# A change to a kernel

A Trainium2 kernel in raw Bass. Each change is traced through the code before it is run; then its result is given, and at the end why.

## The inputs

From the reference program:

~~~python
kernel_name = 'mk_conv_preact_d2_conv_nchw256_7bfb95'
~~~

The reference program's inputs, by name, type and shape:

~~~text
x: float32 [4, 256, 64, 64]
L0_conv_gamma: float32 [256]
L0_conv_beta: float32 [256]
L0_conv_w_qkv: float32 [384, 256]
L0_conv_w_out: float32 [256, 128]
L0_conv_b_out: float32 [256]
L1_conv_w_off: float32 [18, 256, 3, 3]
L1_conv_b_off: float32 [18]
L1_conv_w: float32 [256, 256, 3, 3]
L1_conv_b: float32 [256]
L1_conv_gn_w: float32 [256]
L1_conv_gn_b: float32 [256]
~~~

## The kernel

This version passes the check below. Parts that the changes do not touch are left out, as marked.

~~~python
import concourse.bass as bass
from concourse import mybir
from contextlib import ExitStack
F32 = mybir.dt.float32
F16 = mybir.dt.float16
I32 = mybir.dt.int32
U32 = mybir.dt.uint32
RMAX = bass.bass_isa.ReduceOp.max
ACT = mybir.ActivationFunctionType
ALU = mybir.AluOpType
AX = mybir.AxisListType
B, C, H, W = 4, 256, 64, 64
P = 128
CC = C // P
N = H * W
NC = 512
CHUNKS = N // NC
HEADS, DH = 4, 32
HID = HEADS * DH
SCALE = DH ** -0.5
JT = N // P
K, TAPS = 3, 9
HP, WP = H + 2, W + 2
EPS = 1e-5
GROUP = C // 32
TILES = N // P
LEAD = WP + 1
PTILES = HP * WP // P
PGROUPS = [4] * (PTILES // 4) + [PTILES % 4]
OFFS = 2 * TAPS
CT = NC // P
SUBS = 2
STEPS = SUBS * TAPS
ST = CT // SUBS
MAX_UNITS = CT * HEADS * CHUNKS
LIFT = 2.0 ** 11
ONE = 2.0 ** 15
ROWS = 3 * DH + 3
RING = 3
SUMG = 2
NCORN = 6
NEG_AT = JT - HEADS
SLOTS = STEPS + 2
FROM = 2
SLOT_OF = {FROM + v * (JT - 2 - FROM) // SLOTS: v for v in range(SLOTS)}
def max_plan(conv):
    plan, left = [0] * JT, MAX_UNITS
    for jt in range(FROM, NEG_AT):
        plan[jt] = min(left, (5 if jt in SLOT_OF else 5) if conv else 5)
        left -= plan[jt]
    assert left == 0
    return plan
def build(nc, x, gamma, beta, wqkvT, woutT, bout, woffT, boff, wcT, bconv, gnw, gnb,
# ... lines 54 to 56 left out
    qkp = nc.dram_tensor("qk_parts", (2, 2, HID, N), F16).ap()
    x1s = nc.dram_tensor("x1_scratch", (B, P, CC, N), F32).ap()
    ys = nc.dram_tensor("y_scratch", (P, CC, N), F32).ap()
    tab = nc.dram_tensor("corner_table", (LEAD + HP * WP, 4 * C), F32).ap()
    ctx = ExitStack()
    with ctx:
        def sb(name, shape, dt=F32):
            return ctx.enter_context(nc.sbuf_tensor(name, shape, dt))
# ... lines 65 to 68 left out
        ones = sb("ones", [P, DH])
# ... lines 70 to 78 left out
        kst = kk[:, 0:HEADS * N].rearrange("p (h j) -> p h j", h=HEADS)
# ... lines 80 to 87 left out
        qc = sb("qc", [P, HEADS, NC], F16)
        pflat = [sb(f"probs{i}", [P, HEADS * NC])[:, :] for i in range(2)] + [quarter[0]]
        probs = [t.rearrange("p (h n) -> p h n", h=HEADS) for t in pflat]
        psums = [t.rearrange("p (h n) -> p h n", h=HEADS) for t in quarter[1:3]]
        parts = [sb(f"parts{i}", [P, 2, NC], F16) for i in range(4)]
# ... lines 93 to 122 left out
        ps = ctx.enter_context(nc.psum_tensor("ps", [P, 8, NC], F32))
        banks = [ps[:, i, :] for i in range(8)]
        S, MX = banks[0:2], banks[2:4]
        PV, SUM, VT, Y = banks[4:8]
        WIDE = [ps[:, 2 * i:2 * i + 2, :].rearrange("p b n -> p (b n)") for i in range(3)]
        VB = banks[6:8]
        sems = []
        def sem(name):
            s = ctx.enter_context(nc.semaphore(name))
            sems.append(s)
            return s
# ... lines 134 to 147 left out
        mx_full, mx_read, neg_ready = sem("mx_full"), sem("mx_read"), sem("neg_ready")
        s_full, exp_done, p_used = (sem(n) for n in ("s_full", "exp_done", "p_used"))
        attn_ready, proj_full, x1_ready = sem("attn_ready"), sem("proj_full"), sem("x1_ready")
        idx_ready, w_ready, blend_chain = sem("idx_ready"), sem("w_ready"), sem("blend_chain")
        sum_used, offT_read = sem("sum_used"), sem("offT_read")
        gathered = [sem(f"gathered{i}") for i in range(NCORN)]
        p_added, first_corner = sem("p_added"), sem("first_corner")
        blended, vt_full, vt_sb, conv_done, y_ready = (
            sem(n) for n in ("blended", "vt_full", "vt_sb", "conv_done", "y_ready"))
# ... lines 157 to 161 left out
        def clear():
            nc.gpsimd.dma_reset(range(gathered[0].num, gathered[-1].num + 1))
            nc.gpsimd.sem_clear(range(sems[0].num, sems[-1].num + 1))
            nc.all_engine_barrier()
        def linker(dve):
            n = [0]
            def link(ins):
                n[0] += 1
                ins.then_inc(chain, 1)
                dve.wait_ge(chain, n[0])
            return link
        def dve_moments(link, stats):
            for c in range(CC):
                link(nc.vector.bn_aggr(mv[:, c, :], stats[:, c, :, :].rearrange("p a s -> p (a s)")))
            link(nc.vector.tensor_tensor(mom[:, 1, :], mv[:, :, 0], mv[:, :, 0], ALU.mult))
            link(nc.vector.tensor_tensor(mom[:, 1, :], mom[:, 1, :], mv[:, :, 1], ALU.add))
            nc.vector.tensor_copy(mom[:, 0, :], mv[:, :, 0]).then_inc(mom_ready, 1)
        def pe_group_means(pe, n):
            pe.wait_ge(mom_ready, n)
            nc.tensor.matmul(VT[:, 0:2 * CC], gmean[:, :], mom[:, :, :].rearrange("p s c -> p (s c)"),
                             start=True, stop=True).then_inc(grp_ready, 1)
        def act_root(act, n):
            act.wait_ge(root_in, n)
            nc.scalar.activation(sm[:, 1, :], sm[:, 0, :], ACT.Sqrt).then_inc(root_out, 1)
        def dve_rsqrt(dve, link, out_ap, n):
            dve.wait_ge(root_out, n)
            link(nc.vector.reciprocal(sm[:, 2, :], sm[:, 1, :]))
            link(nc.vector.tensor_tensor(sm[:, 3, :], sm[:, 2, :], sm[:, 2, :], ALU.mult))
            link(nc.vector.tensor_tensor(sm[:, 3, :], sm[:, 3, :], sm[:, 0, :], ALU.mult))
            link(nc.vector.tensor_scalar(sm[:, 3, :], sm[:, 3, :], -0.5, 1.5, ALU.mult, ALU.add))
            link(nc.vector.tensor_tensor(out_ap, sm[:, 3, :], sm[:, 2, :], ALU.mult))
        def dve_group_var(dve, link, n):
            dve.wait_ge(grp_ready, n)
            link(nc.vector.tensor_copy(gm[:, :, :].rearrange("p s c -> p (s c)"), VT[:, 0:2 * CC]))
            link(nc.vector.tensor_tensor(sm[:, 4, :], gm[:, 0, :], gm[:, 0, :], ALU.mult))
            link(nc.vector.tensor_tensor(sm[:, 5, :], gm[:, 1, :], sm[:, 4, :], ALU.subtract))
            nc.vector.tensor_scalar(sm[:, 0, :], sm[:, 5, :], EPS, None, ALU.add).then_inc(root_in, 1)
        def dve_affine(link, dst, rate, weight, bias, done):
            if weight is not None:
                link(nc.vector.tensor_tensor(dst[:, 0, :], rate, weight, ALU.mult))
            link(nc.vector.tensor_tensor(sm[:, 7, :], gm[:, 0, :], dst[:, 0, :], ALU.mult))
            if bias is None:
                nc.vector.tensor_scalar(dst[:, 1, :], sm[:, 7, :], -1.0, None, ALU.mult).then_inc(done, 1)
            else:
                nc.vector.tensor_tensor(dst[:, 1, :], bias, sm[:, 7, :], ALU.subtract).then_inc(done, 1)
        with nc.Block() as block:
            @block.sync
            def _(sp):
                loads = [(ident[:, :], ident_c), (gmean[:, :], gmean_c), (allmean[:, :], all_c),
                         (base[:, :, :], base_c), (wqkv[:, :, :], wqkvT), (wout[:, :], woutT),
                         (wc[:, :, :], wcT)]
                loads += [(vecs[:, i, :], v) for i, v in enumerate((gamma, beta, bout, bconv, gnw, gnb))]
                for dst, src in loads:
                    sp.dma_start(dst, src).then_inc(loaded, 16)
                sp.wait_ge(ones_set, 3)
                sp.dma_start(woff[:, :, 0:OFFS], woffT).then_inc(loaded, 16)
                for t in range(4):
                    sp.dma_start(v_boff[DH * t:DH * t + OFFS, :], boff).then_inc(loaded, 16)
                n = 16 * (len(loads) + 5)
                sp.wait_ge(ring_zero, 1)
                rows = LEAD + HP * WP - PTILES * P
                sp.dma_start(tab[PTILES * P:LEAD + HP * WP, :], corners[0][0:rows, :]).then_inc(stored[0], 16)
                sp.dma_start(tab[0:LEAD, :], corners[0][0:LEAD, :]).then_inc(stored[0], 16)
                sp.wait_ge(stored[0], 32)
                sp.wait_ge(loaded, n)
            @block.gpsimd
            def _(pool):
                nc.gpsimd.memset(ones[:, :], 1.0).then_inc(ones_set, 1)
                nc.gpsimd.memset(woff[:, :, :], 0.0).then_inc(ones_set, 1)
                nc.gpsimd.memset(v_boff[:, :], 0.0).then_inc(ones_set, 1)
                nc.gpsimd.memset(corners[0][:, :], 0.0).then_inc(ring_zero, 1)
            @block.vector
            def _(dve):
                dve.wait_ge(loaded, 16 * 18)
                nc.vector.tensor_copy(identh[:, :], ident[:, :]).then_inc(chain, 1)
        clear()
        def load_q(sp, n):
            cols = bass.ds(n * NC, NC)
            for r, part in enumerate((0, 0, 1)):
                sp.dma_start(qn[DH * r:DH * (r + 1), :, :],
                             qkp[0, part, :, cols].rearrange("(h c) j -> c h j", h=HEADS)).then_inc(q_loaded, 16)
        def pe_max(pe, u, MX=MX):
            t, h, j = u // (HEADS * CHUNKS), u // CHUNKS % HEADS, u % CHUNKS
            if u >= len(MX):
                pe.wait_ge(mx_read, u - len(MX) + 1)
            nc.tensor.matmul(MX[u % len(MX)], qn[0:3 * DH, h, t * P:(t + 1) * P], kst[0:3 * DH, h, j * NC:(j + 1) * NC],
                             start=True, stop=True).then_inc(mx_full, 1)
        def dve_max(dve, u, MX=MX):
            dve.wait_ge(mx_full, u + 1)
            nc.vector.reduce_max(mx[:, u // CHUNKS, u % CHUNKS:u % CHUNKS + 1], MX[u % len(MX)],
                                 AX.X).then_inc(mx_read, 1)
        def dve_neg(dve, link, units, per_row):
            dve.wait_ge(mx_read, units)
            link(nc.vector.reduce_max(neg[:, :], mx[:, :, 0:per_row], AX.X))
            link(nc.vector.tensor_scalar(neg[:, :], neg[:, :], -1.0 / ONE, None, ALU.mult))
            link(nc.vector.tensor_copy(negp[:, :, 0], neg[:, :]))
            link(nc.vector.tensor_tensor(neg2[:, :], neg[:, :], negp[:, :, 0], ALU.subtract))
            link(nc.vector.tensor_copy(negp[:, :, 1], neg2[:, :]))
            nc.vector.tensor_tensor(negp[:, :, 2], neg2[:, :], negp[:, :, 1], ALU.subtract).then_inc(neg_ready, 1)
        def pe_neg(pe, h, units):
            if h == 0:
                pe.wait_ge(neg_ready, 1)
            if h >= 2:
                pe.wait_ge(mx_read, units + h - 1)
            for t in range(CT):
                ins = nc.tensor.matmul(MX[h % 2][3 * DH:ROWS, t * P:(t + 1) * P], negp[:, t * HEADS + h, :],
                                       identh[:, :], start=True, stop=True, tile_position=(0, 3 * DH))
            ins.then_inc(mx_full, 1)
        def dve_neg_rows(dve, h, units):
            dve.wait_ge(mx_full, units + h + 1)
            nc.vector.tensor_copy(qn[3 * DH:ROWS, h, :], MX[h % 2][3 * DH:ROWS, :]).then_inc(mx_read, 1)
        def dve_take_q(dve):
            nc.vector.tensor_copy(qc[0:ROWS, :, :], qn[0:ROWS, :, :])
        PAIRS = CHUNKS // 2
        PUNITS = CT * HEADS * PAIRS
        VUNITS = JT // 4
        def first_max(b, fb):
            with nc.Block() as block:
                @block.sync
                def _(sp):
                    if fb is not None:
                        finish_loads(sp, fb)
                @block.tensor
                def _(pe):
                    if fb is not None:
                        pe_group_means(pe, 1)
                    if b is not None:
                        for u in range(PUNITS):
                            th, j = divmod(u, PAIRS)
                            t, h = divmod(th, HEADS)
                            if u >= 3:
                                pe.wait_ge(mx_read, u - 2)
                            for i in range(2):
                                cols = slice((2 * j + i) * NC, (2 * j + i + 1) * NC)
                                ins = nc.tensor.matmul(WIDE[u % 3][:, i * NC:(i + 1) * NC],
                                                       qn[0:3 * DH, h, t * P:(t + 1) * P], kst[0:3 * DH, h, cols],
                                                       start=True, stop=True)
                            ins.then_inc(mx_full, 1)
                        for h in range(HEADS):
                            pe_neg(pe, h, PUNITS)
                @block.scalar
                def _(act):
                    if fb is not None:
                        act_root(act, 1)
                        act.wait_ge(aff_ready, 1)
                        for i in range(CHUNKS):
                            finish_act(act, i)
                @block.vector
                def _(dve):
                    link = linker(dve)
                    if fb is not None:
                        dve_moments(link, st)
                        dve_group_var(dve, link, 1)
                        dve_rsqrt(dve, link, sm[:, 6, :], 1)
                        dve_affine(link, aff, sm[:, 6, :], v_gnw, v_gnb, aff_ready)
                    if b is not None:
                        for u in range(PUNITS):
                            dve.wait_ge(mx_full, u + 1)
                            nc.vector.reduce_max(mx[:, u // PAIRS, u % PAIRS:u % PAIRS + 1], WIDE[u % 3], AX.X)\
                                .then_inc(mx_read, 1)
                            if fb is not None and u % 8 == 7:
                                finish_dve(dve, u // 8)
                        dve_neg(dve, link, PUNITS, PAIRS)
                        for h in range(HEADS):
                            dve_neg_rows(dve, h, PUNITS)
                        dve.wait_ge(mx_read, PUNITS + HEADS)
                        dve_take_q(dve)
                    else:
                        for n in range(CHUNKS):
                            finish_dve(dve, n)
            clear()
        fbufs = [t.rearrange("p (a c n) -> p a c n", a=2, c=CC) for t in pflat[0:2]]
        def finish_loads(sp, b):
            def load(n):
                if n >= 2:
                    sp.wait_ge(stored[n % 2], 16 * (n // 2))
                cols = slice(n * NC, (n + 1) * NC)
                sp.dma_start(fbufs[n % 2][:, 0, :, :], ys[:, :, cols]).then_inc(in_loaded[n % 2], 16)
                sp.dma_start(fbufs[n % 2][:, 1, :, :], x1s[b, :, :, cols]).then_inc(in_loaded[n % 2], 16)
            load(0)
            for n in range(CHUNKS):
                if n + 1 < CHUNKS:
                    load(n + 1)
                sp.wait_ge(out_ready[n % 2], CC * (n // 2 + 1))
                sp.dma_start(ov[b, :, :, n * NC:(n + 1) * NC], fbufs[n % 2][:, 0, :, :]).then_inc(stored[n % 2], 16)
            for i in range(2):
                sp.wait_ge(stored[i], 16 * CHUNKS // 2)
        def finish_act(act, n):
            act.wait_ge(in_loaded[n % 2], 32 * (n // 2 + 1))
            for c in range(CC):
                nc.scalar.activation(fbufs[n % 2][:, 1, c, :], fbufs[n % 2][:, 1, c, :], ACT.Identity,
                                     bias=aff[:, 1, c:c + 1]).then_inc(norm_act, 1)
        def finish_dve(dve, n):
            dve.wait_ge(norm_act, CC * (n + 1))
            for c in range(CC):
                y = fbufs[n % 2][:, 0, c, :]
                nc.vector.scalar_tensor_tensor(y, y, aff[:, 0, c:c + 1], fbufs[n % 2][:, 1, c, :],
                                               ALU.mult, ALU.add).then_inc(out_ready[n % 2], 1)
        def chunk(b, ic, attn, prev, nxt, conv):
            plan = max_plan(conv) if nxt else [0] * JT
            slot = SLOT_OF if conv else {}
            mx_banks = MX if conv else MX + [VT, Y]
            with nc.Block() as block:
                @block.sync
                def _(sp):
                    if prev:
                        sp.dma_start(xr[:, :, :], xv[b, :, :, bass.ds(ic * NC - NC, NC)]).then_inc(loaded, 16)
                    if nxt:
                        load_q(sp, ic + 1)
                    if prev:
                        sp.wait_ge(x1_ready, CC)
                        sp.dma_start(x1s[b, :, :, bass.ds(ic * NC - NC, NC)], xr[:, :, :]).then_inc(stored[0], 16)
                    if conv:
                        for s in range(SUBS):
                            sp.wait_ge(y_ready, CC * (s + 1))
                            sp.dma_start(ys[:, :, bass.ds(ic * NC + s * ST * P, ST * P)], yc[s][:, :, :])\
                                .then_inc(stored[1], 16)
                    if prev:
                        sp.wait_ge(stored[0], 16)
                    if nxt:
                        sp.wait_ge(q_loaded, 16 * 3)
                    if conv:
                        sp.wait_ge(stored[1], 16 * SUBS)
                @block.gpsimd
                def _(pool):
                    if conv:
                        nc.gpsimd.tensor_copy(idxc[:, :], widx[:, :, :].rearrange("p t k -> p (t k)")
                                              [:, bass.ds(ic * CT * TAPS, CT * TAPS)]).then_inc(idx_ready, 1)
                        pool.wait_ge(idx_ready, 1)
                    def gather(s):
                        for i in range(ST):
                            u = s * ST + i
                            col = (s // TAPS * ST + i) * TAPS + s % TAPS
                            if u >= NCORN:
                                pool.wait_ge(blended, u - NCORN + 1)
                            nc.gpsimd.indirect_dma_start(
                                corners[u % NCORN][:, :], None, tab,
                                bass.IndirectOffsetOnAxis(ap=idxc[:, col:col + 1].bitcast(U32), axis=0))\
                                .then_inc(gathered[u % NCORN], 16)
                    ahead = NCORN // ST
                    if conv:
                        for s in range(ahead):
                            gather(s)
                    for jt in range(JT):
                        g, r = divmod(jt, SUMG)
                        if attn and r and jt < JT - SUMG:
                            n = g * (SUMG - 1) + r - 1
                            pool.wait_ge(exp_done, HEADS * (jt + 1))
                            if r == 1 and g >= 2:
                                pool.wait_ge(sum_used, g - 1)
                            if r > 1:
                                pool.wait_ge(p_added, n)
                            left = probs[(jt - 1) % RING] if r == 1 else psums[g % 2]
                            nc.gpsimd.tensor_tensor(psums[g % 2], left, probs[jt % RING], ALU.add).then_inc(p_added, 1)
                        v = slot.get(jt)
                        if v is not None and v + ahead < STEPS:
                            gather(v + ahead)
                    if conv:
                        for i in range(NCORN):
                            pool.wait_ge(gathered[i], 16 * (ST * STEPS // NCORN))
                @block.scalar
                def _(act):
                    if conv:
                        act.wait_ge(w_ready, 1)
                    def first(s):
                        if s >= 3:
                            act.wait_ge(vt_full, s - 2)
                        for i in range(ST):
                            u = s * ST + i
                            col = (s // TAPS * ST + i) * TAPS + s % TAPS
                            act.wait_ge(gathered[u % NCORN], 16 * (u // NCORN + 1))
                            nc.scalar.activation(vpix[s % 3][:, i, :], corners[u % NCORN][:, 0:C], ACT.Copy,
                                                 scale=wcur[:, 0, col:col + 1]).then_inc(first_corner, 1)
                    def evacuate(s):
                        act.wait_ge(vt_full, s + 1)
                        if s >= 2:
                            act.wait_ge(conv_done, s - 1)
                        nc.scalar.activation(vT[s % 2][:, :, :].rearrange("p c n -> p (c n)"), VT,
                                             ACT.Copy).then_inc(vt_sb, 1)
                    def finish(sub):
                        act.wait_ge(conv_done, TAPS * (sub + 1))
                        for o in range(CC):
                            nc.scalar.activation(yc[sub][:, o, :], Y[:, o * ST * P:(o + 1) * ST * P], ACT.Identity,
                                                 bias=v_bconv[:, o:o + 1]).then_inc(y_ready, 1)
                    for jt in range(JT):
                        v = slot.get(jt)
                        for h in range(HEADS):
                            if attn:
                                u = jt * HEADS + h
                                if h == 0 and jt >= RING:
                                    g, r = divmod(jt - RING, SUMG)
                                    act.wait_ge(p_used, jt - RING + 1)
                                    act.wait_ge(p_added, g * (SUMG - 1) + max(1, r))
                                act.wait_ge(s_full, u + 1)
                                nc.scalar.activation(probs[jt % RING][:, h, :], S[u % 2], ACT.Exp,
                                                     scale=escale[:, :]).then_inc(exp_done, 1)
                            if h == 1 and v is not None:
                                if v == 0:
                                    first(0)
                                if v + 1 < STEPS:
                                    first(v + 1)
                        if v is not None:
                            if 1 <= v <= STEPS:
                                evacuate(v - 1)
                            if v == TAPS + 1:
                                finish(0)
                        if conv and jt == JT - 1:
                            finish(1)
                    if attn:
                        act.wait_ge(sum_used, JT // SUMG + 1)
                        nc.scalar.activation(rsum[:, :], SUM, ACT.Copy).then_inc(attn_ready, 1)
                @block.vector
                def _(dve):
                    link = linker(dve)
                    if conv:
                        nc.vector.tensor_copy(wcur[:, :, :], wall[:, :, :, :].rearrange("p q t k -> p q (t k)")
                                              [:, :, bass.ds(ic * CT * TAPS, CT * TAPS)]).then_inc(w_ready, 1)
                        dve.wait_ge(w_ready, 1)
                    if prev:
                        link(nc.vector.reciprocal(rsum[:, :], rsum[:, :]))
                        nc.vector.tensor_tensor(an[:, :], an[:, :], rsum[:, :], ALU.mult).then_inc(norm_dve, 1)
                    def project():
                        dve.wait_ge(loaded, 16)
                        for o in range(CC):
                            dve.wait_ge(proj_full, o + 1)
                            nc.vector.scalar_tensor_tensor(xr[:, o, :], (VT, Y)[o], v_bout[:, o:o + 1], xr[:, o, :],
                                                           ALU.add, ALU.add).then_inc(x1_ready, 1)
                        for o in range(CC):
                            dve.wait_ge(x1_ready, o + 1)
                            nc.vector.bn_stats(st1[:, o, bass.ds(ic - 1, 1), :].rearrange("p a s -> p (a s)"),
                                               xr[:, o, :])
                    def y_stats(sub):
                        dve.wait_ge(y_ready, CC * (sub + 1))
                        for o in range(CC):
                            nc.vector.bn_stats(st[:, o, bass.ds(ic * SUBS + sub, 1), :].rearrange("p a s -> p (a s)"),
                                               yc[sub][:, o, :])
                    def blend(s, q):
                        for i in range(ST):
                            u = s * ST + i
                            col = (s // TAPS * ST + i) * TAPS + s % TAPS
                            v = vpix[s % 3][:, i, :]
                            if q == 1:
                                dve.wait_ge(gathered[u % NCORN], 16 * (u // NCORN + 1))
                                dve.wait_ge(first_corner, u + 1)
                            else:
                                dve.wait_ge(blend_chain, (s * 2 + q - 2) * ST + i + 1)
                            nc.vector.scalar_tensor_tensor(v, corners[u % NCORN][:, q * C:(q + 1) * C],
                                                           wcur[:, q, col:col + 1], v, ALU.mult, ALU.add)\
                                .then_inc(blended if q == 3 else blend_chain, 1)
                    unit = 0
                    for jt in range(JT):
                        v = slot.get(jt)
                        step = v if v is not None and v < STEPS else None
                        for n in range(max(plan[jt], 3)):
                            if n < plan[jt]:
                                dve_max(dve, unit, mx_banks)
                                unit += 1
                            if step is not None and n < 3:
                                blend(step, n + 1)
                        if prev and jt == FROM - 1:
                            project()
                        if v == TAPS + 2:
                            y_stats(0)
                        if conv and jt == JT - 1:
                            y_stats(1)
                        if nxt and jt == NEG_AT - 1:
                            dve_neg(dve, link, MAX_UNITS, CHUNKS)
                        if nxt and jt >= NEG_AT:
                            dve_neg_rows(dve, jt - NEG_AT, MAX_UNITS)
                    if nxt:
                        dve.wait_ge(mx_read, MAX_UNITS + HEADS)
                        dve.wait_ge(q_loaded, 16 * 3)
                        dve.wait_ge(s_full, JT * HEADS)
                        dve_take_q(dve)
                    if attn:
                        dve.wait_ge(p_used, JT)
                        nc.vector.tensor_copy(an[:, :], PV).then_inc(attn_ready, 1)
                @block.tensor
                def _(pe):
                    def turn(s):
                        pe.wait_ge(blended, ST * (s + 1))
                        if s:
                            pe.wait_ge(vt_sb, s)
                        elif prev:
                            pe.wait_ge(x1_ready, 1)
                        for c in range(CC):
                            for i in range(ST):
                                ins = nc.tensor.transpose(VT[:, (c * ST + i) * P:(c * ST + i + 1) * P],
                                                          vpix[s % 3][:, i, c * P:(c + 1) * P], ident[:, :])
                        ins.then_inc(vt_full, 1)
                    def convolve(s, c):
                        sub, tap = divmod(s, TAPS)
                        if c == 0:
                            pe.wait_ge(vt_sb, s + 1)
                            if tap == 0 and sub:
                                pe.wait_ge(y_ready, CC * sub)
                            if s == 0 and prev:
                                pe.wait_ge(x1_ready, CC)
                        for o in range(CC):
                            ins = nc.tensor.matmul(Y[:, o * ST * P:(o + 1) * ST * P],
                                                   wc[:, c * TAPS + tap, o * P:(o + 1) * P], vT[s % 2][:, c, :],
                                                   start=tap == 0 and c == 0 and o == 0,
                                                   stop=tap == TAPS - 1 and c == CC - 1, skip_group_check=True)
                        if c == CC - 1:
                            ins.then_inc(conv_done, 1)
                    def scores(jt, h):
                        u = jt * HEADS + h
                        if u >= 2:
                            pe.wait_ge(exp_done, u - 1)
                        nc.tensor.matmul(S[u % 2], kst[0:ROWS, h, jt * P:(jt + 1) * P], qc[0:ROWS, h, :], start=True,
                                         stop=True).then_inc(s_full, 1)
                    def weigh(jt):
                        pe.wait_ge(exp_done, HEADS * (jt + 1))
                        for h in range(HEADS):
                            band = slice(h * DH, (h + 1) * DH)
                            ins = nc.tensor.matmul(PV[band, :], vsb[:, jt, band], probs[jt % RING][:, h, :],
                                                   start=jt == 0, stop=jt == JT - 1, tile_position=(0, h * DH),
                                                   skip_group_check=True)
                        ins.then_inc(p_used, 1)
                    def sum_keys(added, start, stop):
                        for h in range(HEADS):
                            ins = nc.tensor.matmul(SUM[h * DH:(h + 1) * DH, :], ones[:, :], added[:, h, :],
                                                   start=start, stop=stop, tile_position=(0, h * DH),
                                                   skip_group_check=True)
                        ins.then_inc(sum_used, 1)
                    def add_up(g):
                        pe.wait_ge(p_added, (SUMG - 1) * (g + 1))
                        sum_keys(psums[g % 2], g == 0, False)
                    unit = 0
                    for jt in range(JT):
                        if nxt and jt == FROM:
                            pe.wait_ge(q_loaded, 16 * 3)
                            if prev and not conv:
                                pe.wait_ge(x1_ready, CC)
                        units = list(range(unit, unit + plan[jt]))
                        unit += plan[jt]
                        v = slot.get(jt)
                        def maxima(m=1):
                            for _ in range(m):
                                if units:
                                    pe_max(pe, units.pop(0), mx_banks)
                        if attn:
                            scores(jt, 0)
                        maxima()
                        if v is not None and v >= 2:
                            convolve(v - 2, 0)
                        if attn:
                            scores(jt, 1)
                        maxima()
                        if attn and jt:
                            weigh(jt - 1)
                        if len(units) > 2:
                            maxima()
                        if attn:
                            scores(jt, 2)
                        maxima(1)
                        if v is not None and 1 <= v <= STEPS:
                            turn(v - 1)
                        if attn and jt > SUMG and (jt - 1) % SUMG == 0:
                            add_up((jt - 1) // SUMG - 1)
                        if attn:
                            scores(jt, 3)
                        maxima()
                        if v is not None and v >= 2:
                            convolve(v - 2, 1)
                        maxima(len(units))
                        if prev and jt == FROM - 1:
                            pe.wait_ge(norm_dve, 1)
                            for o in range(CC):
                                nc.tensor.matmul((VT, Y)[o], wout[:, o * P:(o + 1) * P], an[:, :], start=True,
                                                 stop=True).then_inc(proj_full, 1)
                        if nxt and jt >= NEG_AT:
                            pe_neg(pe, jt - NEG_AT, MAX_UNITS)
                    if attn:
                        sum_keys(probs[(JT - 2) % RING], False, False)
                        weigh(JT - 1)
                        sum_keys(probs[(JT - 1) % RING], False, True)
            clear()
        def load_k(sp, h, units):
            for i in range(4):
                sp.wait_ge(stored[i], 16 * units // 4)
            for r, part in enumerate((0, 1, 0)):
                sp.dma_start(kst[DH * r:DH * (r + 1), h:h + 2, :],
                             qkp[1, part, h * DH:(h + 2) * DH, :].rearrange("(h c) j -> c h j", h=2))\
                    .then_inc(k_loaded, 16)
        def between(pb, b):
            pre = 1 if pb is not None else 0
            with nc.Block() as block:
                @block.sync
                def _(sp):
                    if pb is not None:
                        for c in range(CC):
                            sp.dma_start(xs[:, c, :], x1s[pb, :, c, :]).then_inc(loaded, 16)
                        sp.wait_ge(norm_act, 1)
                        sp.wait_ge(norm_dve, 1)
                    if b is not None:
                        for c in range(CC):
                            sp.dma_start(xs[:, c, :], xv[b, :, c, :]).then_inc(x_loaded, 16)
                    if pb is not None:
                        for g, m in enumerate(PGROUPS):
                            sp.wait_ge(px_act, g + 1)
                            sp.wait_ge(px_dve, min(g + 1, PTILES // 4))
                            for q in range(4):
                                first = LEAD + 4 * g * P - (q // 2 * WP + q % 2)
                                dst = tab[first:first + m * P, q * C:(q + 1) * C].rearrange("(t p) c -> p t c", p=P)
                                src = corners[g % 4][:, 0:m * C].rearrange("p (t c) -> p t c", t=m)
                                sp.dma_start(dst, src).then_inc(px_stored[g % 4], 16)
                    if b is not None:
                        for i in range(2 * CHUNKS):
                            which, n = 1 - i // CHUNKS, i % CHUNKS
                            sp.wait_ge(qk_lo, i + 1)
                            sp.dma_start(qkp[which, :, :, n * NC:(n + 1) * NC].rearrange("r p n -> p r n"),
                                         parts[i % 4][:, :, :]).then_inc(stored[i % 4], 16)
                            if i == CHUNKS - 1:
                                load_k(sp, 2, CHUNKS)
                        load_k(sp, 0, 2 * CHUNKS)
                        load_q(sp, 0)
                        sp.wait_ge(k_loaded, 16 * 6)
                        sp.wait_ge(q_loaded, 16 * 3)
                        sp.wait_ge(x_loaded, 16 * CC)
                    if pb is not None:
                        for i in range(4):
                            sp.wait_ge(px_stored[i], 64 * len(PGROUPS[i::4]))
                @block.gpsimd
                def _(pool):
                    if pb is not None:
                        for c in range(CC):
                            nc.gpsimd.memset(h1[:, c, 0, :], 0.0)
                            nc.gpsimd.memset(h1[:, c, HP - 1, :], 0.0)
                            nc.gpsimd.memset(h1[:, c, 1:HP - 1, 0:1], 0.0)
                            nc.gpsimd.memset(h1[:, c, 1:HP - 1, WP - 1:WP], 0.0).then_inc(ring_zero, 1)
                    if b is not None:
                        pool.wait_ge(amax_ready, 1)
                        nc.gpsimd.partition_all_reduce(pow2[:, :], amax2[:, :], P, RMAX).then_inc(amax_all, 1)
                        for h, units in ((2, CHUNKS), (0, 2 * CHUNKS)):
                            pool.wait_ge(qk_lo, units)
                            nc.gpsimd.memset(kst[3 * DH:ROWS, h:h + 2, :], ONE).then_inc(ones_set, 1)
                @block.scalar
                def _(act):
                    if pb is not None:
                        act_root(act, 1)
                        act.wait_ge(aff_ready, 1)
                        act.wait_ge(loaded, 16 * CC)
                        nc.scalar.activation(h1[:, 0, 1:H + 1, 1:W + 1],
                                             xs[:, 0, :].rearrange("p (y x) -> p y x", x=W), ACT.Identity,
                                             bias=aff[:, 1, 0:1], scale=aff[:, 0, 0:1]).then_inc(norm_act, 1)
                        for r in range(2):
                            act.wait_ge(off_full, r + 1)
                            nc.scalar.activation(pflat[0][:, r * NC:(r + 1) * NC], S[r], ACT.Identity,
                                                 bias=v_boff[:, :]).then_inc(off_sb, 1)
                    if b is not None:
                        act_root(act, pre + 1)
                        act_root(act, pre + 2)
                        act.wait_ge(aff_ready, pre + 1)
                        nc.scalar.activation(xs[:, 0, :], xs[:, 0, :], ACT.Identity, bias=affx[:, 1, 0:1],
                                             scale=affx[:, 0, 0:1]).then_inc(norm_act, 1)
                    if pb is not None:
                        for j in range(0, PTILES // 2, 2):
                            if j >= 8:
                                act.wait_ge(px_stored[j // 2 % 4], 64 * (j // 8))
                            act.wait_ge(px_full, j + 1)
                            nc.scalar.activation(corners[j // 2 % 4][:, 0:NC], banks[4 + j % 4], ACT.Copy)\
                                .then_inc(px_act, 1)
                    if b is not None:
                        for i in range(2 * CHUNKS):
                            which, n = 1 - i // CHUNKS, i % CHUNKS
                            act.wait_ge(qk_ps, i + 1)
                            nc.scalar.activation(qkf[:, which, n * NC:(n + 1) * NC], banks[i % 4], ACT.Copy)\
                                .then_inc(qk_sb, 1)
                        def act_values(act, i):
                            act.wait_ge(v_ps, i + 1)
                            nc.scalar.activation(vsb[:, 4 * i:4 * i + 4, :].rearrange("p j c -> p (j c)"),
                                                 VB[i % 2], ACT.Copy).then_inc(v_sb, 1)
                        act.wait_ge(lift_ready, 1)
                        for i in range(2 * CHUNKS):
                            which, n = 1 - i // CHUNKS, i % CHUNKS
                            if i >= 4:
                                act.wait_ge(stored[i % 4], 16 * (i // 4))
                            act.wait_ge(qk_sb, i + 1)
                            nc.scalar.activation(parts[i % 4][:, 0, :], qkf[:, which, n * NC:(n + 1) * NC], ACT.Copy,
                                                 scale=lift[:, which:which + 1]).then_inc(qk_hi, 1)
                            if i % 2:
                                act_values(act, i // 2)
                @block.tensor
                def _(pe):
                    if pb is not None:
# ... lines 748 to 751 left out
                        for r in range(2):
                            for c in range(CC):
                                for tap in range(TAPS):
                                    ky, kx = divmod(tap, K)
                                    for t in range(4):
                                        y0 = 8 * (4 * r + t) + ky
                                        ins = nc.tensor.matmul(
                                            S[r][DH * t:DH * (t + 1), :], woff[:, c * TAPS + tap, :],
                                            h1[:, c, y0:y0 + 8, kx:kx + W], start=c == 0 and tap == 0,
                                            stop=c == CC - 1 and tap == TAPS - 1, tile_position=(0, DH * t),
                                            skip_group_check=True)
                            ins.then_inc(off_full, 1)
                    if b is not None:
                        pe_group_means(pe, pre + 1)
                    if pb is not None:
                        for r in range(2):
                            pe.wait_ge(off_sb, r + 1)
                            for q in range(4):
                                ins = nc.tensor.transpose(MX[r][:, q * P:(q + 1) * P],
                                                          pflat[0][:, r * NC + q * P:r * NC + (q + 1) * P], ident[:, :])
                            ins.then_inc(offT_full, 1)
                    if b is not None:
                        pe.wait_ge(mom_ready, pre + 2)
                        nc.tensor.matmul(VT[:, 4 * CC:5 * CC], allmean[:, :], sm[:, 9, :], start=True, stop=True)\
                            .then_inc(grp_ready, 1)
                        pe.wait_ge(root_in, pre + 2)
                    if pb is not None:
                        for j in range(PTILES // 2):
                            if j >= 4:
                                pe.wait_ge(px_dve if j % 2 else px_act, (j - 4) // 2 + 1)
                            for i in range(2):
                                for c in range(CC):
                                    e0 = (2 * j + i) * P
                                    ins = nc.tensor.transpose(
                                        banks[4 + j % 4][:, (i * CC + c) * P:(i * CC + c + 1) * P],
                                        h1flat[:, c, e0:e0 + P], ident[:, :])
                            ins.then_inc(px_full, 1)
                    if b is not None:
                        pe.wait_ge(norm_act, pre + 1)
# ... lines 791 to 794 left out
                        for i in range(2 * CHUNKS):
# ... lines 796 to 798 left out
                            for c in range(CC):
                                ins = nc.tensor.matmul(banks[i % 4], wqkv[:, c, which * HID:(which + 1) * HID],
                                                       xs[:, c, n * NC:(n + 1) * NC], start=c == 0, stop=c == CC - 1)
                            ins.then_inc(qk_ps, 1)
                        for i in range(VUNITS):
                            if i >= 2:
                                pe.wait_ge(v_sb, i - 1)
                            elif pb is not None:
                                pe.wait_ge(px_act, (PTILES // 2 + 1) // 2)
                                pe.wait_ge(px_dve, PTILES // 4)
                            for q in range(4):
                                j = 4 * i + q
                                for c in range(CC):
                                    ins = nc.tensor.matmul(VB[i % 2][:, q * P:(q + 1) * P],
                                                           xs[:, c, j * P:(j + 1) * P], wqkv[:, c, 2 * HID:3 * HID],
                                                           start=c == 0, stop=c == CC - 1)
                            ins.then_inc(v_ps, 1)
                @block.vector
                def _(dve):
# ... lines 818 to 828 left out
                    if b is not None:
                        dve.wait_ge(x_loaded, 16 * CC)
                        for c in range(CC):
                            for n in range(CHUNKS):
                                ins = nc.vector.bn_stats(st1[:, c, n, :], xs[:, c, n * NC:(n + 1) * NC])
                        link(ins)
                        dve_moments(link, st1)
                        dve_group_var(dve, link, pre + 1)
# ... lines 837 to 839 left out
                        dve.wait_ge(grp_ready, pre + 2)
                        link(nc.vector.reduce_sum(sm[:, 10, 0:1], VT[:, 4 * CC:5 * CC], AX.X))
                        link(nc.vector.tensor_scalar(sm[:, 0, 0:1], sm[:, 10, 0:1], EPS, None, ALU.add))
                        nc.vector.tensor_copy(sm[:, 0, 1:2], sm[:, 0, 0:1]).then_inc(root_in, 1)
# ... lines 844 to 849 left out
                    if pb is not None:
                        for r in range(2):
                            dve.wait_ge(offT_full, r + 1)
                            nc.vector.tensor_copy(
                                offall[:, 16 * r:16 * (r + 1), :].rearrange("p (t q) o -> p q t o", t=4),
                                MX[r].rearrange("p (q t o) -> p q t o", q=4, t=4)[:, :, :, 0:OFFS])\
                                .then_inc(offT_read, 1)
                        for j in range(1, PTILES // 2, 2):
# ... lines 858 to 862 left out
                    if b is not None:
                        for i in range(2 * CHUNKS):
                            which, n = 1 - i // CHUNKS, i % CHUNKS
                            dve.wait_ge(qk_sb, i + 1)
                            nc.vector.reduce_max(amax[:, which, n:n + 1], qkf[:, which, n * NC:(n + 1) * NC], AX.X,
                                                 apply_absolute_value=True).then_inc(amax_read, 1)
                        dve.wait_ge(amax_read, 2 * CHUNKS)
                        link(nc.vector.reduce_max(amax2[:, :], amax[:, :, :], AX.X))
                        nc.vector.tensor_scalar(amax2[:, :], amax2[:, :], 1e-30, None, ALU.max).then_inc(amax_ready, 1)
                        dve.wait_ge(amax_all, 1)
                        link(nc.vector.tensor_scalar(pow2[:, :].bitcast(I32), pow2[:, :].bitcast(I32), 0x7F800000, None,
# ... lines 874 to 888 left out
        def sample_points(link):
# ... lines 890 to 892 left out
            link(nc.vector.tensor_tensor(pos, pos, base[:, :, :].rearrange("p t o -> p (t o)"), ALU.add))
            link(nc.vector.tensor_scalar(pos, pos, 0.0, float(HP - 1), ALU.max, ALU.min))
            whole = t0.bitcast(I32)
            link(nc.vector.tensor_copy(whole, pos))
# ... lines 897 to 911 left out
            link(nc.vector.tensor_copy(widx[:, :, :], t0v))
        def attend(b, conv):
            chunk(b, 0, True, False, True, conv)
            with nc.Fori(1, CHUNKS - 1) as ic:
                chunk(b, ic, True, True, True, conv)
            chunk(b, CHUNKS - 1, True, True, False, conv)
            chunk(b, CHUNKS, False, True, False, False)
# ... lines 919 to 933 left out
def kernel(**inputs):
# ... lines 935 to 939 left out
    def halves(v):
        return v.reshape(CC, P).T
# ... lines 942 to 966 left out
    args = [nc.dram_tensor(f"in_{k}", v.shape, _mybir.dt.float32, kind="ExternalInput").ap() for k, v in arrays.items()]
    out = nc.dram_tensor("out_0", (B, C, H, W), _mybir.dt.float32, kind="ExternalOutput").ap()
# ... lines 969 to 972 left out
~~~

## The check

Each version is built for the chip and then run in the instruction-level simulator with its race detector on. The run must end, and the outputs must be finite and agree with the reference within bounds. A version can fail by a data race, a semaphore race, a deadlock, NaN or inf, wrong values, a read of memory that it has not written, or a refusal by the build. The simulator fills memory that was never written with NaN and refuses most reads of bytes that still belong to an earlier tile.

## Change 1, to the kernel above

~~~diff
--- before.py
+++ after.py
@@ -360,7 +360,8 @@
         def chunk(b, ic, attn, prev, nxt, conv):
             plan = max_plan(conv) if nxt else [0] * JT
             slot = SLOT_OF if conv else {}
-            mx_banks = MX if conv else MX + [VT, Y]
+            mx_banks = MX if conv else MX + [Y]
+            s_banks = [S[u % 2] if conv or u < FROM * HEADS else (S + [VT])[u % 3] for u in range(JT * HEADS)]
             with nc.Block() as block:
                 @block.sync
                 def _(sp):
@@ -451,9 +452,10 @@
                                 if h == 0 and jt >= RING:
                                     g, r = divmod(jt - RING, SUMG)
                                     act.wait_ge(p_used, jt - RING + 1)
-                                    act.wait_ge(p_added, g * (SUMG - 1) + max(1, r))
+                                    if g < JT // SUMG - 1:
+                                        act.wait_ge(p_added, g * (SUMG - 1) + max(1, r))
                                 act.wait_ge(s_full, u + 1)
-                                nc.scalar.activation(probs[jt % RING][:, h, :], S[u % 2], ACT.Exp,
+                                nc.scalar.activation(probs[jt % RING][:, h, :], s_banks[u], ACT.Exp,
                                                      scale=escale[:, :]).then_inc(exp_done, 1)
                             if h == 1 and v is not None:
                                 if v == 0:
@@ -468,7 +470,7 @@
                         if conv and jt == JT - 1:
                             finish(1)
                     if attn:
-                        act.wait_ge(sum_used, JT // SUMG + 1)
+                        act.wait_ge(sum_used, JT // SUMG - 1 + SUMG)
                         nc.scalar.activation(rsum[:, :], SUM, ACT.Copy).then_inc(attn_ready, 1)
                 @block.vector
                 def _(dve):
@@ -566,24 +568,29 @@
                             ins.then_inc(conv_done, 1)
                     def scores(jt, h):
                         u = jt * HEADS + h
-                        if u >= 2:
-                            pe.wait_ge(exp_done, u - 1)
-                        nc.tensor.matmul(S[u % 2], kst[0:ROWS, h, jt * P:(jt + 1) * P], qc[0:ROWS, h, :], start=True,
+                        earlier = max((n for n in range(u) if s_banks[n] is s_banks[u]), default=None)
+                        if earlier is not None:
+                            pe.wait_ge(exp_done, earlier + 1)
+                        elif prev and u >= FROM * HEADS:
+                            pe.wait_ge(x1_ready, 1)
+                        nc.tensor.matmul(s_banks[u], kst[0:ROWS, h, jt * P:(jt + 1) * P], qc[0:ROWS, h, :], start=True,
                                          stop=True).then_inc(s_full, 1)
+                    def sum_keys(added, start, stop):
+                        for h in range(HEADS):
+                            ins = nc.tensor.matmul(SUM[h * DH:(h + 1) * DH, :], ones[:, :], added[:, h, :],
+                                                   start=start, stop=stop, tile_position=(0, h * DH),
+                                                   skip_group_check=True)
+                        ins.then_inc(sum_used, 1)
                     def weigh(jt):
                         pe.wait_ge(exp_done, HEADS * (jt + 1))
+                        if jt >= JT - SUMG:
+                            sum_keys(probs[jt % RING], False, jt == JT - 1)
                         for h in range(HEADS):
                             band = slice(h * DH, (h + 1) * DH)
                             ins = nc.tensor.matmul(PV[band, :], vsb[:, jt, band], probs[jt % RING][:, h, :],
                                                    start=jt == 0, stop=jt == JT - 1, tile_position=(0, h * DH),
                                                    skip_group_check=True)
                         ins.then_inc(p_used, 1)
-                    def sum_keys(added, start, stop):
-                        for h in range(HEADS):
-                            ins = nc.tensor.matmul(SUM[h * DH:(h + 1) * DH, :], ones[:, :], added[:, h, :],
-                                                   start=start, stop=stop, tile_position=(0, h * DH),
-                                                   skip_group_check=True)
-                        ins.then_inc(sum_used, 1)
                     def add_up(g):
                         pe.wait_ge(p_added, (SUMG - 1) * (g + 1))
                         sum_keys(psums[g % 2], g == 0, False)
@@ -633,9 +640,7 @@
                         if nxt and jt >= NEG_AT:
                             pe_neg(pe, jt - NEG_AT, MAX_UNITS)
                     if attn:
-                        sum_keys(probs[(JT - 2) % RING], False, False)
                         weigh(JT - 1)
-                        sum_keys(probs[(JT - 1) % RING], False, True)
             clear()
         def load_k(sp, h, units):
             for i in range(4):
~~~

### Trace

1. The hunks, in order.
   - `mx_banks` in `chunk`: without conv it goes from four banks (MX, VT, Y) to three (MX, Y). New list `s_banks`, 128 entries: S alternating with conv or for u < 8, otherwise S and VT in rotation by u % 3.
   - ACT: the `p_added` wait gains the condition `g < JT // SUMG - 1`; the Exp reads `s_banks[u]`.
   - ACT tail: the `sum_used` target is written `JT // SUMG - 1 + SUMG`.
   - PE `scores`: the wait follows the last user of the same bank, or `x1_ready` for a first use; the output is `s_banks[u]`.
   - PE `weigh`: for the last SUMG key tiles it calls `sum_keys` first; the definition of `sum_keys` moves up.
   - PE tail: the two separate `sum_keys` calls go.

2. Constants: JT = 32, HEADS = 4, CHUNKS = 8, FROM = 2, SUMG = 2, RING = 3, NEG_AT = 28, MAX_UNITS = 4·4·8 = 128. Banks: S = 0, 1; MX = 2, 3; PV = 4; SUM = 5; VT = 6; Y = 7. `max_plan` gives 5 units for jt 2 to 26 (125) and 3 at jt 27, so 128 and the assert holds.

3. Do two owners share a bank without conv? Scores use 0, 1, 6; maxima 2, 3, 7; PV 4; SUM 5. `turn` writes VT and `convolve` writes Y only where `v` is not None, and `slot` is `{}` without conv. With conv, `s_banks` is S[u % 2] throughout and `mx_banks` is MX, so VT and Y stay with the convolution. The remaining sharer is the projection, taken in step 5.

4. Score ring without conv, by hand. u = 0, 1: no earlier entry, u < 8, no wait. u = 2: earlier 0, waits `exp_done` 1. u = 7: earlier 5, waits 6. u = 8: 8 % 3 = 2, VT, no earlier entry. u = 9: bank 0, whose last user is 6, waits 7. u = 10: bank 1, last user 7, waits 8. u = 11: VT, last user 8, waits 9. u = 64: bank 1, last user 61, waits 62. u = 127: bank 1, last user 124, waits 125. Exp number n performs increment n + 1, so each wait covers the Exp that read the bank. The identity test works because `banks` holds one object per bank and S, MX and VT refer to those objects. ACT waits `s_full` u + 1 and reads the same `s_banks[u]`. With conv, earlier is u - 2 and the wait is u - 1, the former value. No target exceeds the old u - 1, so this wait adds no new cycle.

5. Does u = 8 overwrite the projection before DVE has read it? At jt = 1 PE writes `(VT, Y)[o]`; DVE reads VT in `project()` and increments `x1_ready` with that instruction, then reads Y for its second increment. At jt = 2 `scores(2, 0)` takes the branch `elif prev and u >= FROM * HEADS: pe.wait_ge(x1_ready, 1)`, exactly the VT read. In the middle chunks `nxt` also gives the wait for CC = 2 before it. In the last chunk `nxt` is False, so the elif alone guards. DVE may still read Y then, but that is bank 7 against 6; the Trainium skill's PSUM page has different banks running clean together. In the first chunk `prev` is False, and VT's earlier users lie behind the `all_engine_barrier` in `clear()`.

6. Can that wait hang? DVE reaches `project()` at jt = 1, since plan[0] and plan[1] are 0; it needs `loaded` 16 from the sync queue and `proj_full`, which PE issues at the end of jt = 1 after `norm_dve` 1. DVE gives `norm_dve` at its start. Nothing in that path needs score 8. It completes.

7. Maxima on three banks. u = 0, 1, 2 run without a wait; u = 3 waits `mx_read` 1, u = 127 waits 125. DVE reads `MX[u % len(MX)]` with the same list and increments after each. The first maximum on Y is u = 2 at jt = 2, behind `x1_ready` CC when `prev` holds. PE runs at most three units ahead and DVE needs only `mx_full` in the same order, so the narrower ring cannot block it. `pe_neg` then writes banks 2 and 3 with the global MX: `neg_ready` follows DVE's `mx_read` 128, so every maximum has been read.

8. Does the new ACT condition drop a needed wait? `g, r = divmod(jt - RING, SUMG)` reaches at most jt - 3 = 28, g = 14, r = 0. The bound is 32 // 2 - 1 = 15, so the condition is always true. Trip jt = 3: g = 0, waits 1. jt = 16: 13 gives g = 6, r = 1, waits 7. jt = 31: waits 15. Pool makes adds for jt = 1, 3, ..., 29, fifteen in all, and the fifteenth needs `exp_done` 120, that is jt = 29. Target 15 is reachable before jt = 31's Exps.

9. The key sum. `add_up` runs at jt = 3, 5, ..., 31 for g = 0 to 14, covering tiles 0 to 29. `weigh(30)` is called at jt = 31 before `add_up(14)`, and `weigh(31)` after the loop; they add tiles 30 and 31. Each tile is counted once. `start` is True only for g = 0 at jt = 3, the first write of the SUM group on every band, and the last matmul carries stop. The changed order of additions moves only rounding.

10. Are tiles 30 and 31 complete and intact when summed? `sum_keys` in `weigh` follows `exp_done` 124 and 128. They sit in slots 0 and 1, and no later Exp in the chunk writes them. Tile 28, in slot 1 before 31, is guarded by `p_used` 29 and `p_added` 15.

11. `sum_used` numbering: add_up(0) to add_up(13) give 14, weigh(30) 15, add_up(14) 16, weigh(31) 17. ACT's target is 16 - 1 + 2 = 17. Does the inserted increment mislead Pool? Pool waits g - 1, at most 13 for g = 14, all below 15, and add_up(12) is what frees psums[0]. All increments come from PE, whose matmuls complete in program order by the Trainium skill's TensorE page, so each value has one source.

12. With the last sum before the last PV matmuls, ACT may read SUM (bank 5) while PE writes PV (bank 4): different banks. DVE reads PV only after `p_used` 32, on the last matmul of weigh(31). `rsum` is rewritten after DVE's use of it, since PE passed `norm_dve` at jt = 1 before those sums. `dve_take_q` still waits `s_full` 128 before it overwrites `qc`.

13. Legality: the VT score output is one 512-column fp32 bank written by PE with start=True and read by ACT, as for S. No SBUF is added. `sum_keys` is defined before `weigh` is called. The left-out lines decide none of this.

14. Weighing: no fault was found. The riskiest new access is score 8 on VT after the projection, worst in the last chunk where the `nxt` wait is absent; it is closed by `pe.wait_ge(x1_ready, 1)` in the elif. The forecast is a pass.

Verdict before the run: it passes the check (chance of passing: 95 in 100).

### Result

The version passed the check.

## Why change 1 passed

A near version deadlocked:

~~~text
DeadlockException: Deadlock detected!
simulate(): machine quiescent with 57 timeline(s) still parked — deadlock:
  core 0 I-2476: parked on SemWait { wait: SyncWait { sync_type: semaphore, id: 139, ant_name: Some("x1_ready"), wait_mode: sem_ge_imm, wait_value: Some(2), wait_reg: None }, receive_overhead_ns: 0 }
  core 0 I-2482: parked on SemWait { wait: SyncWait { sync_type: semaphore, id: 135, ant_name: Some("exp_done"), wait_mode: sem_ge_imm, wait_value: Some(8), wait_reg: None }, receive_overhead_ns: 35 }
[cut]
~~~

From that version to this one:

~~~diff
--- before.py
+++ after.py
@@ -572,5 +572,5 @@
                         if earlier is not None:
                             pe.wait_ge(exp_done, earlier + 1)
-                        elif u and prev:
+                        elif prev and u >= FROM * HEADS:
                             pe.wait_ge(x1_ready, 1)
                         nc.tensor.matmul(s_banks[u], kst[0:ROWS, h, jt * P:(jt + 1) * P], qc[0:ROWS, h, :], start=True,
~~~

The place most likely to break is the first score written to VT, u = 8. In a chunk with `prev`, VT still holds the projection that DVE reads in `project()`. The bank has no earlier score, so `earlier` is None and only `elif prev and u >= FROM * HEADS: pe.wait_ge(x1_ready, 1)` orders that write in the last chunk. The middle chunks also have the `nxt` wait for CC = 2. By u = 8, PE has already issued the projection, at the end of jt = 1.

The near version tested `elif u and prev`. Score u = 1 is the first use of bank 1, so it took the branch at jt = 0. PE then waited for `x1_ready` 1 in front of its own projection matmuls. DVE increments `x1_ready` only after `proj_full`, so the cycle closes on every schedule. That rule comes from the code: PE's waits and matmuls stand in one program order.

The message shows a parked wait for `x1_ready` 2, likely the sync queue's `sp.wait_ge(x1_ready, CC)`, and one for `exp_done` 8, likely Pool's add at jt = 1. Both look like victims; the PE wait itself would be in the cut part. The new bound exempts u = 0 and u = 1 and keeps the wait at u = 8. Dropping that wait altogether was not run.

On a chip. No chip run of this version is shown, and a pass in the simulator leaves that open.

The trace in hindsight. The forecast was right. Step 5 decided it by closing the VT overwrite with the `elif` wait, and step 6 showed that the wait can be met, because nothing before the projection needs score 8. Step 4 had already noted that u = 0 and u = 1 have no earlier entry and take no wait, which is exactly where the near version hung. The recount agrees: `sum_used` ends at 17, `p_added` at 15, and the last maximum waits for 125. No step rested on left-out lines or a guess. The result settles, for the simulator, that the three-bank rings and the moved key sums end without a reported race.

To carry over. When a PSUM bank ring takes in a bank that another phase used earlier in the block, list every entry that is the first user of its bank. Check that the handover wait covers the borrowed bank's first use, and that no entry ahead of the producing matmuls on the same PE queue takes it.
